# A change to a kernel

A Trainium2 kernel in raw Bass. Each change is traced through the code before it is run; then its result is given, and at the end why.

## The kernel

This version passes the check below. Parts that the changes do not touch are left out, as marked.

~~~python
from contextlib import ExitStack
import concourse.bass as bass
from concourse import mybir
P = 128
F32 = mybir.dt.float32
BF16 = mybir.dt.bfloat16
ALU = mybir.AluOpType
ACT = mybir.ActivationFunctionType
AX_X = mybir.AxisListType.X
HEADS = 16
HD = 8
WIN = 32
HOP = WIN // 2
EPS = 1e-5
SCALE = float(HD) ** -0.5
QUAD = 32
HQ = QUAD // HD
# ... lines 18 to 58 stand in the diff
    FF = f_w1.shape[1]
    NF = FF // P
    TPB = L // P
    T = B * TPB
    assert C == P == HEADS * HD and NF * P == 512
    HOP_T = NW * HOP
    assert (L - P) // P * HOP_T + (NW - 1) * HOP + WIN <= L
    with ExitStack() as ctx:
        def sb(name, shape, dt=F32):
            return ctx.enter_context(nc.sbuf_tensor(name, shape, dt))
        def sem(name):
            return ctx.enter_context(nc.semaphore(name))
        xw = sb("xw", [P, T, C])
        xs = [sb(f"x{i}", [P, T, C]) for i in range(5)]
        wqkv_a, wout_a = sb("wqkv_a", [P, 3 * C]), sb("wout_a", [P, C])
        wout_one = sb("wout_one", [P, HQ, C])
        wqkv_b, wout_b = sb("wqkv_b", [P, 3 * C]), sb("wout_b", [P, C])
        w1, w2 = sb("w1", [P, FF]), sb("w2", [P, NF, C])
        BIAS = [("a_qkv", a_bqkv, 3 * C), ("a_out", a_bout, C), ("f1", f_b1, FF), ("f2", f_b2, C),
                ("b_qkv", b_bqkv, 3 * C), ("b_out", b_bout, C)]
        nb = sum(n for _, _, n in BIAS)
        PARTS = 3
# ... lines 81 to 83 left out
        bias = sb("bias", [PARTS, nb], BF16)
        bias_up = sb("bias_up", [PARTS * NF, P], BF16)
        chunk_of = sb("chunk_of", [PARTS * NF, NF, P], BF16)
        at, bias_at = 0, {}
        for name, _, n in BIAS:
# ... lines 89 to 106 stand in the diff
        k_a = sb("k_a", [P, 2, NW, C])
# ... lines 108 to 114 stand in the diff
        e_sum_a = sb("e_sum_a", [P, NW])
        e_inv_a = sb("e_inv_a", [P, 2, NW])
        e_diag = sb("e_diag", [P, 2, NW, HEADS, HD])
        eT = sb("eT", [P, 2, NW, P])
        o_a = sb("o_a", [P, 2, NW * GROUPS, HD])
        o_turned = sb("o_turned", [P, 2, HQ, NW * GROUPS, HD])
        hT = {k: sb(f"hT_{k}", [P, 2, NF, P]) for k in ("f1", "f2")}
# ... lines 122 to 141 stand in the diff
        x_in = sem("x_in")
        w_in = {k: sem(f"w_{k}_in") for k in ("a_qkv", "a_out", "f", "b")}
        bias_in = sem("bias_in")
        bias_steps, bias_parts_ready, bias_ready = (
            sem("bias_steps"), sem("bias_parts_ready"), sem("bias_ready"))
        chunks_ready = sem("chunks_ready")
        const_steps, scalars_ready = sem("const_steps"), sem("scalars_ready")
        ident_ready, masks_ready = sem("ident_ready"), sem("masks_ready")
# ... lines 150 to 157 stand in the diff
        x_ready = [x_in] + [sem(f"x{i}_ready") for i in range(1, 5)]
        qkv_psum_a, qk_ready_a, v_ready_a = sem("qkv_psum_a"), sem("qk_ready_a"), sem("v_ready_a")
        gram_psum, gram_ready, gram_own_ready = sem("gram_psum"), sem("gram_ready"), sem("gram_own_ready")
        logit_ready, logit_max_ready, logit_low_ready = (
            sem("logit_ready"), sem("logit_max_ready"), sem("logit_low_ready"))
        e_ready_a, e_sum_ready_a, e_inv_ready_a = sem("e_ready_a"), sem("e_sum_ready_a"), sem("e_inv_ready_a")
        e_diag_ready, eT_psum, eT_ready = sem("e_diag_ready"), sem("eT_psum"), sem("eT_ready")
        o_psum, o_ready, o_turned_ready = sem("o_psum"), sem("o_ready"), sem("o_turned_ready")
        w_out_ready = sem("w_out_ready")
        y_psum = {k: sem(f"y_psum_{k}") for k in LN}
        h_psum = {k: sem(f"h_psum_{k}") for k in ("f1", "f2")}
        h_ready = {k: sem(f"h_ready_{k}") for k in ("f1", "f2")}
        qkv_psum_b, qkv_ready_b = sem("qkv_psum_b"), sem("qkv_ready_b")
        qk_ready_own, pv_ready_own = sem("qk_ready_own"), sem("pv_ready_own")
        qk_ready_pool, pv_ready_pool = sem("qk_ready_pool"), sem("pv_ready_pool")
        s_ready_own, s_ready_pool = sem("s_ready_own"), sem("s_ready_pool")
        s_max_ready, s_low_ready, p_ready = sem("s_max_ready"), sem("s_low_ready"), sem("p_ready")
        p_sum_ready, p_inv_ready = sem("p_sum_ready"), sem("p_inv_ready")
        c_ready_own, c_ready_pool = sem("c_ready_own"), sem("c_ready_pool")
        c_ready, cT_psum, cT_ready = sem("c_ready"), sem("cT_psum"), sem("cT_ready")
        out_stored = sem("out_stored")
        LN_IN = {"a": None, "f1": 1, "b": 2, "f2": 3}
# ... lines 180 to 193 stand in the diff
            def load_windows(first, last, done):
                for b in range(B):
                    lo, hi = max(first, b * TPB), min(last, (b + 1) * TPB)
                    if lo >= hi:
                        continue
                    for n in range(NW):
                        at = (lo - b * TPB) * HOP_T + n * HOP
                        src = x[b, at:at + WIN, :]
                        src = bass.AP(src.tensor, src.offset, [[C, WIN], [HOP_T * C, hi - lo], [1, C]])
                        sp.dma_start(xw[WIN * n:WIN * (n + 1), lo:hi, :], src).then_inc(done, 16)
            load_windows(0, n_early, xw_in[0])
            sp.dma_start(wqkv_a[:, :], a_wqkv).then_inc(w_in["a_qkv"], 16)
            load_windows(n_early, T, xw_in[1])
            sp.wait_ge(bias_parts_ready, 1)
            up_rows = slice(bias_at["f1"].start // P, bias_at["f1"].stop // P)
            for k in range(PARTS):
                sp.dma_start(bias[k:k + 1, :].rearrange("a (r n) -> a r n", n=P),
                              bias_part[:, k, :]).then_inc(bias_ready, 16)
                sp.dma_start(bias_up[NF * k:NF * (k + 1), :], bias_part[up_rows, k, :]).then_inc(bias_ready, 16)
            sp.dma_start(wout_a[:, :], a_wout).then_inc(w_in["a_out"], 16)
            for j in range(GROUPS):
                sp.dma_start(xs[0][P // GROUPS * j:P // GROUPS * (j + 1), :, :], x_rows[j]).then_inc(x_in, 16)
            sp.dma_start(w1[:, :], f_w1).then_inc(w_in["f"], 16)
# ... lines 217 to 227 stand in the diff
            nc.gpsimd.memset(ident[:, :], 0.0).then_inc(const_steps, 1)
# ... lines 229 to 237 stand in the diff
            nc.gpsimd.affine_select(out=head_mask[:, :, :], in_=head_mask[:, :, :], compare_op=ALU.is_ge,
                                    fill=0.0, base=0, pattern=[[-HD, HEADS], [0, HD]],
                                    channel_multiplier=1).then_inc(const_steps, 1)
            pool.wait_ge(const_steps, 3)
            nc.gpsimd.affine_select(out=head_mask[:, :, :], in_=head_mask[:, :, :], compare_op=ALU.is_ge,
                                    fill=0.0, base=HD - 1, pattern=[[HD, HEADS], [0, HD]],
                                    channel_multiplier=-1).then_inc(const_steps, 1)
            for k in range(PARTS):
                pool.wait_ge(chunks_ready, k + 1)
# ... lines 247 to 270 stand in the diff
                nc.gpsimd.tensor_tensor(gram_own[:, t.half], gram[:, t.half],
                                        quad_mask[:, :, :].unsqueeze(1).broadcast_to([P, NW, HQ, HD]),
                                        ALU.mult).then_inc(gram_own_ready, 1)
            def a_spread(t):
                wait(pool, e_ready_a, t.n + 1)
                wait(pool, eT_psum, t.n - 1)
                nc.gpsimd.tensor_tensor(
                    e_diag[:, t.half],
                    e_a[:, t.half].unsqueeze(2).broadcast_to([P, NW, HEADS, HD]),
                    head_mask[:, :, :].unsqueeze(1).broadcast_to([P, NW, HEADS, HD]),
                    ALU.mult).then_inc(e_diag_ready, 1)
# ... lines 282 to 294 stand in the diff
            for name, b, n in BIAS:
                act.dma_start(bias32[at // P:(at + n) // P, :], b.rearrange("(a n) -> a n", n=P)
                              ).then_inc(bias_in, 16)
                at += n
            act.wait_ge(const_steps, 4)
            for g in range(P // QUAD):
                rows = slice(QUAD * g, QUAD * (g + 1))
                last = nc.scalar.activation(quad_mask[rows, :, :], head_mask[rows, HQ * g:HQ * (g + 1), :],
# ... lines 303 to 314 stand in the diff
                wait(act, reader, t.n - 1)
                nc.scalar.activation(xnT[k][:, t.half, :], psum, ACT.Copy).then_inc(xnT_ready[k], 1)
            def a_turn(t):
                copy_xnT("a", t, ps_in[:, 3 * C:4 * C], qkv_psum_a)
# ... lines 319 to 325 stand in the diff
                    rows = slice(WIN * n, WIN * (n + 1))
                    last = nc.scalar.activation(k_a[rows, t.half, n, :], ps_in[rows, C:2 * C], ACT.Copy)
                last.then_inc(qk_ready_a, 1)
                wait(act, o_psum, t.n - 1)
                nc.scalar.activation(vT_a[:, t.half, :], ps_in[:, 2 * C:3 * C], ACT.Copy
                                     ).then_inc(v_ready_a, 1)
# ... lines 332 to 338 stand in the diff
                                                pg[rows, :, rows], ACT.Copy)
                last.then_inc(gram_ready, 1)
            def a_exp(t):
                wait(act, logit_low_ready, t.n + 1)
                wait(act, e_inv_ready_a, t.n - 1)
                wait(act, e_diag_ready, t.n - 1)
                nc.scalar.activation(e_a[:, t.half], logit_low[:, t.half], ACT.Exp, scale=SCALE
                                     ).then_inc(e_ready_a, 1)
# ... lines 347 to 353 stand in the diff
            def turn(k):
                return lambda t: copy_xnT(k, t, ps_f[k][:, 0:P], h_psum[k])
            def up(k):
                def run(t):
                    wait(act, h_psum[k], t.n + 1)
                    wait(act, y_psum[k], t.n - 1)
                    nc.scalar.activation(hT[k][:, t.half].rearrange("p k c -> p (k c)"), ps_f[k][:, :],
# ... lines 361 to 371 stand in the diff
                wait(act, c_ready, t.n - 1)
                nc.scalar.activation(p_b[:, t.half], s_low[:, t.half], ACT.Exp, scale=SCALE
                                     ).then_inc(p_ready, 1)
# ... lines 375 to 390 stand in the diff
            src = bias32
            for k in range(PARTS):
                last = nc.vector.tensor_copy(bias_part[:, k, :], src[:, :])
                if k < PARTS - 1:
                    last.then_inc(bias_steps, 1)
                    dve.wait_ge(bias_steps, steps + 1)
                    nc.vector.tensor_tensor(bias_rest[:, :], src[:, :], bias_part[:, k, :],
                                            ALU.subtract).then_inc(bias_steps, 1)
                    steps += 2
# ... lines 400 to 423 stand in the diff
                nc.vector.tensor_tensor(wout_one[:, :, :], wout_a[:, :].unsqueeze(1).broadcast_to([P, HQ, C]),
                                        quad_mask[:, :, 0:1].broadcast_to([P, HQ, C]), ALU.mult
# ... lines 426 to 450 stand in the diff
                h = t.half
                wait(dve, e_ready_a, t.n + 1)
                nc.vector.tensor_reduce(e_sum_a[:, :], e_a[:, h], AX_X, ALU.add).then_inc(e_sum_ready_a, 1)
# ... lines 454 to 460 stand in the diff
                wait(dve, o_turned_ready, t.n - 1)
                nc.vector.tensor_tensor(
                    o_a[:, t.half].rearrange("p (j n) c -> p n j c", n=NW),
                    ps_out[:, 0:P].rearrange("p (n j c) -> p n j c", n=NW, j=GROUPS),
                    e_inv_a[:, t.half, :].unsqueeze(2).unsqueeze(3).broadcast_to([P, NW, GROUPS, HD]),
                    ALU.mult).then_inc(o_ready, 1)
            def a_turn_out(t):
                wait(dve, o_ready, t.n + 1)
                wait(dve, y_psum["a"], t.n - 1)
                nc.vector.transpose(o_turned[:, t.half].rearrange("p h m d -> p m h d"),
                                    o_a[:, t.half].unsqueeze(2).broadcast_to([P, NW * GROUPS, HQ, HD])
                                    ).then_inc(o_turned_ready, 1)
            def a_project(t):
                add_residual("a", t, 0, 1, ps_out[:, C:2 * C])
            def down(k):
                return lambda t: add_residual(k, t, *FFN[k], ps_f[k][:, 0:C])
# ... lines 477 to 483 stand in the diff
                    wait(dve, made, t.n + 1)
                    nc.vector.tensor_reduce(s_b[:, heads, :], qk[:, t.half, heads], AX_X, ALU.add
                                            ).then_inc(ready, 1)
                return run
# ... lines 488 to 504 stand in the diff
                nc.vector.tensor_reduce(p_sum[:, :], p_b[:, t.half], AX_X, ALU.add).then_inc(p_sum_ready, 1)
            def b_c(heads, made, ready):
                def run(t):
                    wait(dve, made, t.n + 1)
                    nc.vector.tensor_reduce(c_raw[:, heads, :], pv[:, t.half, heads], AX_X, ALU.add
                                            ).then_inc(ready, 1)
                return run
            def b_inv(t):
                wait(dve, p_sum_ready, t.n + 1)
                nc.vector.reciprocal(p_inv[:, :], p_sum[:, :]).then_inc(p_inv_ready, 1)
            def b_scale(t):
                wait(dve, p_inv_ready, t.n + 1)
# ... lines 517 to 538 stand in the diff
            pe.wait_ge(ones_ready, 1)
            def mm(psum, lhsT, rhs, start=False, stop=False):
                return nc.tensor.matmul(psum, lhsT, rhs, start=start, stop=stop)
            def turn_in(k, t, psum):
# ... lines 543 to 549 stand in the diff
            def a_qkv(t):
                wait(pe, xnT_ready["a"], t.n + 1)
                if first(t):
                    pe.wait_ge(w_in["a_qkv"], 16)
                    pe.wait_ge(bias_ready, 16 * 2 * PARTS)
                xT = xnT["a"][:, t.half, :]
                b = bias[:, bias_at["a_qkv"]]
                mm(ps_in[:, 0:2 * C], xT, wqkv_a[:, 0:2 * C], start=True)
                mm(ps_in[:, 0:2 * C], ones[:, :], b[:, 0:2 * C], stop=True)
                mm(ps_in[:, 2 * C:3 * C], wqkv_a[:, 2 * C:3 * C], xT, start=True)
# ... lines 560 to 573 stand in the diff
                wait(pe, eT_ready, t.n + 1)
                wait(pe, v_ready_a, t.n + 1)
                wait(pe, x_ready[1], t.n)
                for n in range(NW):
                    cols = slice(WIN * n, WIN * (n + 1))
                    last = mm(ps_out[:, cols], eT[:, t.half, n, :], vT_a[:, t.half, cols], start=True, stop=True)
                last.then_inc(o_psum, 1)
            def a_project(t):
# ... lines 582 to 585 left out
                for i in range(HQ):
                    mm(ps_out[:, C:2 * C], o_turned[:, t.half, i].rearrange("p m d -> p (m d)"),
                       wout_one[:, i, :], start=i == 0)
                mm(ps_out[:, C:2 * C], ones[:, :], bias[:, bias_at["a_out"]], stop=True
                   ).then_inc(y_psum["a"], 1)
            def turn(k):
                def run(t):
                    wait(pe, x_ready[FFN[k][1]], t.n)
                    turn_in(k, t, ps_f[k][:, 0:P])
                return run
            def up(k):
                def run(t):
                    if first(t):
                        pe.wait_ge(w_in["f"], 32)
                        pe.wait_ge(chunks_ready, 1 + PARTS)
                    wait(pe, xnT_ready[k], t.n + 1)
                    mm(ps_f[k][:, :], bias_up[:, :], chunk_of[:, :, :].rearrange("r i n -> r (i n)"), start=True)
                    for i in range(NF):
                        cols = slice(P * i, P * (i + 1))
                        last = mm(ps_f[k][:, cols], w1[:, cols], xnT[k][:, t.half, :], stop=i == NF - 1)
                    last.then_inc(h_psum[k], 1)
                return run
            def down(k):
                def run(t):
                    wait(pe, h_ready[k], t.n + 1)
                    for i in range(NF):
                        mm(ps_f[k][:, 0:C], hT[k][:, t.half, i, :], w2[:, i, :], start=i == 0)
# ... lines 613 to 637 stand in the diff
                         "b_turn_out": b_turn_out, "b_project": b_project})
_INS = ["L0_attn_a_x", "L0_attn_a_W_qkv", "L0_attn_a_b_qkv", "L0_attn_a_W_out", "L0_attn_a_b_out",
        "L0_attn_b_W_qkv", "L0_attn_b_b_qkv", "L0_attn_b_W_out", "L0_attn_b_b_out",
        "L0_ffn_w1", "L0_ffn_b1", "L0_ffn_w2", "L0_ffn_b2"]
def kernel(**inputs):
# ... lines 643 to 653 left out
    shape = inputs["L0_attn_a_x"].shape
# ... lines 655 to 658 left out
~~~

## The check

Each version is built for the chip and then run in the instruction-level simulator with its race detector on. The run must end, and the outputs must be finite and agree with the reference within bounds. A version can fail by a data race, a semaphore race, a deadlock, NaN or inf, wrong values, a read of memory that it has not written, or a refusal by the build. The simulator fills memory that was never written with NaN and refuses most reads of bytes that still belong to an earlier tile.

## Change 1, to the kernel above

~~~diff
--- before.py
+++ after.py
@@ -18,41 +18,34 @@
 ROWS_PER_WIN = WIN
 NW = P // ROWS_PER_WIN
 GROUPS = WIN // HD
-STEP = [("b_xn", 5), ("a_gram", 2), ("b_max", 6), ("a_sums", 3), ("b_softmax", 6), ("b_project", 7),
-        ("f1_xn", 4), ("a_stats", 0), ("f2_stats", 7), ("a_context", 3), ("b_pv", 6), ("b_turn", 5),
-        ("a_xn", 1), ("f2_norm", 7), ("b_sums", 6), ("a_turn_out", 3), ("f1_turn", 4), ("f2_xn", 8),
-        ("b_qkv", 5), ("a_logits", 2), ("a_turn", 1), ("b_c_own", 6), ("b_pv_pool", 6), ("b_inv", 6),
-        ("b_qk", 5), ("f2_turn", 8), ("f1_up", 4), ("f2_up", 8), ("b_c_pool", 6), ("a_project", 3),
-        ("b_s_own", 5), ("b_qk_pool", 5), ("f1_down", 4), ("f1_stats", 3), ("b_scale", 6),
-        ("b_stats", 4), ("a_norm", 0), ("a_exp", 2), ("f1_norm", 3), ("b_norm", 4), ("b_s_pool", 5),
-        ("a_qkv", 1), ("b_turn_out", 6), ("f2_down", 8), ("a_spread", 2), ("ln", 0)]
-LAG = max(d for _, d in STEP)
 LN = ("a", "f1", "b", "f2")
-LN_LAG = {k: dict(STEP)[k + "_norm"] for k in LN}
+LEAD = {"a_stats": 0.0, "a_norm": 1.0}
+FRONT = {"a_xn": 0.0, "a_turn": 0.6, "a_qkv": 1.4, "a_gram": 4.5, "a_logits": 6.5, "a_exp": 7.5,
+         "a_spread": 8.0, "a_sums": 9.0, "a_context": 11.0, "a_turn_out": 12.0, "a_project": 13.0,
+         "f1_stats": 14.5, "f1_norm": 15.0, "f1_xn": 15.5, "f1_turn": 17.0, "f1_up": 18.0, "f1_down": 20.5}
+BACK = {"b_stats": 0.0, "b_norm": 0.5, "b_xn": 1.0, "b_turn": 2.5, "b_qkv": 3.5, "b_qk": 5.0, "b_qk_pool": 5.0, "b_s_own": 6.5, "b_s_pool": 8.0,
+        "b_max": 8.5, "b_softmax": 9.0, "b_sums": 10.5, "b_pv": 10.0, "b_pv_pool": 10.0, "b_inv": 11.0, "b_c_own": 12.0,
+        "b_c_pool": 13.5, "b_scale": 14.0, "b_turn_out": 14.5, "b_project": 15.0, "f2_stats": 16.0, "f2_norm": 16.5,
+        "f2_xn": 17.0, "f2_turn": 18.5, "f2_up": 19.5, "f2_down": 22.0}
+LEAD_BEGIN = [-6.0] * 2 + [2.0] * 6 + [14.0] * 8
+FRONT_BEGIN = [9.0 * t for t in range(16)]
+BACK_BEGIN = [24.0 + 11.0 * t for t in range(16)]
+CHAINS = (LEAD_BEGIN, LEAD), (FRONT_BEGIN, FRONT), (BACK_BEGIN, BACK)
 OWN_QK, POOL_QK = slice(0, 5), slice(5, HEADS)
 OWN_PV, POOL_PV = slice(0, 5), slice(5, HEADS)
 class Tile:
-    def __init__(self, n, half):
-        self.n, self.half = n, half
+    def __init__(self, n):
+        self.n, self.half = n, n % 2
 def wait(eng, sem, count):
-    if isinstance(count, int) and count <= 0:
-        return
-    eng.wait_ge(sem, count)
-def walk(eng, tiles, stages):
-    def at(s):
-        for name, lag in STEP:
-            if name in stages and 0 <= s - lag < tiles + (max(LN_LAG.values()) if name == "ln" else 0):
-                stages[name](Tile(s - lag, (s - lag) % 2))
-    begin = LAG + 2
-    for s in range(begin):
-        at(s)
-    with eng.Fori(0, (tiles - begin) // 2) as pair:
-        for odd in range(2):
-            for name, lag in STEP:
-                if name in stages:
-                    stages[name](Tile(pair * 2 + (begin + odd - lag), (begin + odd - lag) % 2))
-    for s in range(begin + (tiles - begin) // 2 * 2, tiles + LAG):
-        at(s)
+    if count > 0:
+        eng.wait_ge(sem, count)
+def walk(tiles, stages):
+    places = []
+    for name in stages:
+        begin, place = next((b, p) for b, p in CHAINS if name in p)
+        places += [(begin[t] + place[name], t, name) for t in range(tiles)]
+    for _, t, name in sorted(places):
+        stages[name](Tile(t))
 def hybrid_block(nc, x, a_wqkv, a_bqkv, a_wout, a_bout, b_wqkv, b_bqkv, b_wout, b_bout,
                  f_w1, f_b1, f_w2, f_b2, out):
     B, L, C = x.shape
@@ -89,18 +82,15 @@
             bias_at[name] = slice(at, at + n)
             at += n
         ones = sb("ones", [PARTS, P], BF16)
-        wait_carrier = sb("wait_carrier", [P, len(LN)])
-        minus_one, minus_half, eps = (
-            sb(name, [P, len(LN)]) for name in ("minus_one", "minus_half", "eps"))
+        minus_half = sb("minus_half", [P, T])
         ident = sb("ident", [P, P])
         head_mask = sb("head_mask", [P, HEADS, HD])
         quad_mask = sb("quad_mask", [P, HQ, HD])
         sums = {k: sb(f"sums_{k}", [P, 2, 6]) for k in LN}
-        mv = sb("mv", [P, 2, len(LN), 2])
-        spread = sb("spread", [P, 2, len(LN)])
-        minus = sb("minus", [P, 2, len(LN)])
-        rstd = sb("rstd", [P, 2, len(LN)])
-        shift = sb("shift", [P, 2, len(LN)])
+        slots = {k: T if k == "a" else 2 for k in LN}
+        mv = {k: sb(f"mv_{k}", [P, slots[k], 2]) for k in LN}
+        spread, rstd, shift = (
+            {k: sb(f"{name}_{k}", [P, slots[k]]) for k in LN} for name in ("spread", "rstd", "shift"))
         xn = {k: sb(f"xn_{k}", [P, 2, C]) for k in LN}
         xnT = {k: sb(f"xnT_{k}", [P, 2, P]) for k in LN}
         q_a = sb("q_a", [P, 2, C])
@@ -108,7 +98,6 @@
         vT_a = sb("vT_a", [P, 2, P])
         gram = sb("gram", [P, 2, NW, HQ, HD])
         gram_own = sb("gram_own", [P, 2, NW, HQ, HD])
-        logit = sb("logit", [P, NW, HD])
         logit_max = sb("logit_max", [P, NW])
         logit_low = sb("logit_low", [P, 2, NW, HD])
         e_a = sb("e_a", [P, 2, NW, HD])
@@ -122,20 +111,22 @@
         qkv_b = sb("qkv_b", [P, 2, HEADS, 3, HD])
         qk = sb("qk", [P, 2, HEADS, HEADS, HD])
         pv = sb("pv", [P, 2, HEADS, HD, HEADS])
-        s_b = sb("s_b", [P, HEADS, HEADS])
         s_max = sb("s_max", [P, HEADS])
         s_low = sb("s_low", [P, 2, HEADS, HEADS])
         p_b = sb("p_b", [P, 2, HEADS, HEADS])
         p_sum = sb("p_sum", [P, HEADS])
         p_inv = sb("p_inv", [P, HEADS])
-        c_raw = sb("c_raw", [P, HEADS, HD])
         c_b = sb("c_b", [P, 2, HEADS, HD])
         cT_b = sb("cT_b", [P, 2, P])
         def bank(name):
             return ctx.enter_context(nc.psum_tensor(name, [P, 512], F32))
-        ps_in, ps_gram, ps_eT, ps_out = bank("ps_in"), bank("ps_gram"), bank("ps_eT"), bank("ps_out")
+        ps_in, ps_mix, ps_out = bank("ps_in"), bank("ps_mix"), bank("ps_out")
         ps_f = {k: bank(f"ps_{k}") for k in ("f1", "f2")}
-        ps_b_in, ps_b_out = bank("ps_b_in"), bank("ps_b_out")
+        ps_b = [bank(f"ps_b_{h}") for h in range(2)]
+        ps_dve = bank("ps_dve")
+        s_b = ps_dve[:, 0:HEADS * HEADS].rearrange("p (h g) -> p h g", g=HEADS)
+        c_raw = ps_dve[:, 2 * C:3 * C].rearrange("p (h d) -> p h d", d=HD)
+        logit = ps_dve[:, 3 * C:3 * C + NW * HD].rearrange("p (n e) -> p n e", e=HD)
         n_early = 2
         xw_in = [sem("xw_first_in"), sem("xw_rest_in")]
         windows_loads = [16 * NW, 16 * NW * B]
@@ -150,8 +141,8 @@
         zeros_ready, ones_ready = sem("zeros_ready"), sem("ones_ready")
         ln_sums = {k: sem(f"ln_sums_{k}") for k in LN}
         ln_mv = {k: sem(f"ln_mv_{k}") for k in LN}
-        mv_zeros_ready = sem("mv_zeros_ready")
-        ln_spread, ln_rstd, ln_ready = sem("ln_spread"), sem("ln_rstd"), sem("ln_ready")
+        ln_spread, ln_rstd, ln_ready = (
+            {k: sem(f"{name}_{k}") for k in LN} for name in ("ln_spread", "ln_rstd", "ln_ready"))
         xn_ready = {k: sem(f"xn_ready_{k}") for k in LN}
         xnT_psum = {k: sem(f"xnT_psum_{k}") for k in LN}
         xnT_ready = {k: sem(f"xnT_ready_{k}") for k in LN}
@@ -180,14 +171,18 @@
         FFN = {"f1": (1, 2), "f2": (3, 4)}
         x_rows = x.rearrange("b (i m j) c -> j m (b i) c", j=GROUPS, m=P // GROUPS)
         out_rows = out.rearrange("b (i m j) c -> (b i) j m c", j=GROUPS, m=P // GROUPS)
-        def q_times_k(t, heads):
+        def qkv_psum(t, part):
+            return ps_b[t.half][:, 0:3 * C].rearrange("p (h s d) -> p h s d", s=3, d=HD)[:, :, part, :]
+        def q_times_k(t, heads, k):
             shape = [P, heads.stop - heads.start, HEADS, HD]
-            return (qkv_b[:, t.half, :, 1, :].unsqueeze(1).broadcast_to(shape),
+            return (k.unsqueeze(1).broadcast_to(shape),
                     qkv_b[:, t.half, heads, 0, :].unsqueeze(2).broadcast_to(shape))
-        def v_times_p(t, heads):
+        def v_times_p(t, heads, v):
             shape = [P, heads.stop - heads.start, HD, HEADS]
-            return (qkv_b[:, t.half, :, 2, :].rearrange("p h d -> p d h").unsqueeze(1).broadcast_to(shape),
+            return (v.rearrange("p h d -> p d h").unsqueeze(1).broadcast_to(shape),
                     p_b[:, t.half, heads, :].unsqueeze(2).broadcast_to(shape))
+        A_BATCHES = [range(0, n_early), range(n_early, T // 2), range(T // 2, T)]
+        batch_of = [i for i, batch in enumerate(A_BATCHES) for _ in batch]
         block = ctx.enter_context(nc.Block())
         @block.sync
         def _(sp):
@@ -217,11 +212,9 @@
             sp.dma_start(w2[:, :, :], f_w2.rearrange("(k p) c -> p k c", p=P)).then_inc(w_in["f"], 16)
             sp.dma_start(wqkv_b[:, :], b_wqkv).then_inc(w_in["b"], 16)
             sp.dma_start(wout_b[:, :], b_wout).then_inc(w_in["b"], 16)
-            def store(t):
-                wait(sp, x_ready[4], t.n + 1)
-                sp.dma_start(out_rows[t.n], xs[4][:, t.n, :]).then_inc(out_stored, 16)
-            with sp.Fori(0, T) as t:
-                store(Tile(t, None))
+            for t in range(T):
+                sp.wait_ge(x_ready[4], t + 1)
+                sp.dma_start(out_rows[t], xs[4][:, t, :]).then_inc(out_stored, 16)
             sp.wait_ge(out_stored, 16 * T)
         @block.gpsimd
         def _(pool):
@@ -229,9 +222,7 @@
             nc.gpsimd.memset(head_mask[:, :, :], 1.0).then_inc(const_steps, 1)
             nc.gpsimd.memset(ones[:, :], 1.0).then_inc(ones_ready, 1)
             nc.gpsimd.memset(chunk_of[:, :, :], 0.0).then_inc(chunks_ready, 1)
-            nc.gpsimd.memset(minus_one[:, :], -1.0).then_inc(scalars_ready, 1)
             nc.gpsimd.memset(minus_half[:, :], -0.5).then_inc(scalars_ready, 1)
-            nc.gpsimd.memset(eps[:, :], EPS).then_inc(scalars_ready, 1)
             pool.wait_ge(const_steps, 2)
             nc.gpsimd.affine_select(out=ident[:, :], in_=ident[:, :], compare_op=ALU.not_equal, fill=1.0,
                                     base=0, pattern=[[-1, P]], channel_multiplier=1).then_inc(ident_ready, 1)
@@ -247,24 +238,37 @@
                 nc.gpsimd.affine_select(out=chunk_of[:, :, :], in_=chunk_of[:, :, :],
                                         compare_op=ALU.not_equal, fill=1.0, base=-NF * k,
                                         pattern=[[-1, NF], [0, P]], channel_multiplier=1).then_inc(chunks_ready, 1)
-            pool.wait_ge(scalars_ready, 3)
-            pool.wait_ge(mv_zeros_ready, 1)
+            pool.wait_ge(scalars_ready, 1)
             pool.wait_ge(masks_ready, 1)
-            def ln(s):
-                def tile_count(k, more):
-                    count = s.n - LN_LAG[k] + more
-                    return min(count, T) if isinstance(count, int) else count
-                h = s.half
-                for k in LN:
-                    wait(pool, ln_mv[k], tile_count(k, 1))
-                    wait(pool, xn_ready[k], tile_count(k, -1))
-                nc.gpsimd.tensor_tensor(spread[:, h], mv[:, h, :, 1], eps[:, :], ALU.add).then_inc(ln_spread, 1)
-                nc.gpsimd.tensor_tensor(minus[:, h], mv[:, h, :, 0], minus_one[:, :], ALU.mult)
-                wait(pool, ln_spread, s.n + 1)
-                nc.gpsimd.tensor_tensor(rstd[:, h], spread[:, h], minus_half[:, :], ALU.pow
-                                        ).then_inc(ln_rstd, 1)
-                wait(pool, ln_rstd, s.n + 1)
-                nc.gpsimd.tensor_tensor(shift[:, h], minus[:, h], rstd[:, h], ALU.mult).then_inc(ln_ready, 1)
+            def scales(k, at, done):
+                n = at.stop - at.start
+                nc.gpsimd.tensor_scalar(spread[k][:, at], mv[k][:, at, 1], EPS, 1.0, ALU.add, ALU.mult
+                                        ).then_inc(ln_spread[k], 1)
+                pool.wait_ge(ln_spread[k], done)
+                nc.gpsimd.tensor_tensor(rstd[k][:, at], spread[k][:, at], minus_half[:, 0:n], ALU.pow
+                                        ).then_inc(ln_rstd[k], 1)
+                pool.wait_ge(ln_rstd[k], done if n == 1 else (done + 1) // 2)
+                if n == 1:
+                    nc.gpsimd.tensor_scalar(shift[k][:, at], mv[k][:, at, 0], -1.0, rstd[k][:, at],
+                                            ALU.mult, ALU.mult).then_inc(ln_ready[k], 1)
+                else:
+                    nc.gpsimd.tensor_tensor(spread[k][:, at], mv[k][:, at, 0], rstd[k][:, at], ALU.mult
+                                            ).then_inc(ln_spread[k], 1)
+                    pool.wait_ge(ln_spread[k], done + 1)
+                    nc.gpsimd.tensor_scalar(shift[k][:, at], spread[k][:, at], -1.0, 1.0,
+                                            ALU.mult, ALU.mult).then_inc(ln_ready[k], 1)
+            def a_norm(t):
+                batch = A_BATCHES[batch_of[t.n]]
+                if t.n != batch.start:
+                    return
+                pool.wait_ge(ln_mv["a"], batch.stop)
+                scales("a", slice(batch.start, batch.stop), 2 * batch_of[t.n] + 1)
+            def norm(k):
+                def run(t):
+                    wait(pool, ln_mv[k], t.n + 1)
+                    wait(pool, xn_ready[k], t.n - 1)
+                    scales(k, slice(t.half, t.half + 1), t.n + 1)
+                return run
             def a_logits(t):
                 wait(pool, gram_ready, t.n + 1)
                 wait(pool, logit_ready, t.n - 1)
@@ -282,13 +286,16 @@
             def b_qk_pool(t):
                 wait(pool, qkv_ready_b, t.n + 1)
                 wait(pool, s_ready_pool, t.n - 1)
-                nc.gpsimd.tensor_tensor(qk[:, t.half, POOL_QK], *q_times_k(t, POOL_QK), ALU.mult).then_inc(qk_ready_pool, 1)
+                nc.gpsimd.tensor_tensor(qk[:, t.half, POOL_QK], *q_times_k(t, POOL_QK, qkv_b[:, t.half, :, 1, :]),
+                                        ALU.mult).then_inc(qk_ready_pool, 1)
             def b_pv_pool(t):
                 wait(pool, p_ready, t.n + 1)
                 wait(pool, c_ready_pool, t.n - 1)
-                nc.gpsimd.tensor_tensor(pv[:, t.half, POOL_PV], *v_times_p(t, POOL_PV), ALU.mult).then_inc(pv_ready_pool, 1)
-            walk(pool, T, {"ln": ln, "a_logits": a_logits, "a_spread": a_spread,
-                           "b_qk_pool": b_qk_pool, "b_pv_pool": b_pv_pool})
+                nc.gpsimd.tensor_tensor(pv[:, t.half, POOL_PV], *v_times_p(t, POOL_PV, qkv_b[:, t.half, :, 2, :]),
+                                        ALU.mult).then_inc(pv_ready_pool, 1)
+            walk(T, {"a_norm": a_norm, "a_logits": a_logits, "a_spread": a_spread, "f1_norm": norm("f1"),
+                     "b_norm": norm("b"), "b_qk_pool": b_qk_pool, "b_pv_pool": b_pv_pool,
+                     "f2_norm": norm("f2")})
         @block.scalar
         def _(act):
             at = 0
@@ -303,12 +310,11 @@
                                             ACT.Copy)
             last.then_inc(masks_ready, 1)
             def normalise(k, t):
-                src = xw if k == "a" else xs[LN_IN[k]]
-                i, h = LN.index(k), (t.half + LN_LAG[k]) % 2
-                wait(act, ln_ready, t.n + LN_LAG[k] + 1)
+                src, i = (xw, t.n) if k == "a" else (xs[LN_IN[k]], t.half)
+                act.wait_ge(ln_ready[k], batch_of[t.n] + 1 if k == "a" else t.n + 1)
                 wait(act, xnT_psum[k], t.n - 1)
                 nc.scalar.activation(xn[k][:, t.half, :], src[:, t.n, :], ACT.Identity,
-                                     bias=shift[:, h, i:i + 1], scale=rstd[:, h, i:i + 1]
+                                     bias=shift[k][:, i:i + 1], scale=rstd[k][:, i:i + 1]
                                      ).then_inc(xn_ready[k], 1)
             def copy_xnT(k, t, psum, reader):
                 wait(act, xnT_psum[k], t.n + 1)
@@ -319,7 +325,7 @@
             def a_qkv(t):
                 wait(act, qkv_psum_a, t.n + 1)
                 wait(act, gram_psum, t.n - 1)
-                if isinstance(t.n, int) and t.n == 0:
+                if t.n == 0:
                     act.wait_ge(zeros_ready, 1)
                 nc.scalar.activation(q_a[:, t.half, :], ps_in[:, 0:C], ACT.Copy)
                 for n in range(NW):
@@ -332,7 +338,7 @@
             def a_gram(t):
                 wait(act, gram_psum, t.n + 1)
                 wait(act, gram_own_ready, t.n - 1)
-                pg = ps_gram[:, :].rearrange("p (n c) -> p n c", n=NW)
+                pg = ps_mix[:, :].rearrange("p (n c) -> p n c", n=NW)
                 for g in range(P // QUAD):
                     rows = slice(QUAD * g, QUAD * (g + 1))
                     last = nc.scalar.activation(gram[rows, t.half].rearrange("p n h e -> p n (h e)"),
@@ -347,7 +353,7 @@
             def a_spread(t):
                 wait(act, eT_psum, t.n + 1)
                 wait(act, o_psum, t.n - 1)
-                nc.scalar.activation(eT[:, t.half].rearrange("p n c -> p (n c)"), ps_eT[:, :], ACT.Copy
+                nc.scalar.activation(eT[:, t.half].rearrange("p n c -> p (n c)"), ps_mix[:, :], ACT.Copy
                                      ).then_inc(eT_ready, 1)
             def norm(k):
                 return lambda t: normalise(k, t)
@@ -361,11 +367,11 @@
                                          ACT.Gelu).then_inc(h_ready[k], 1)
                 return run
             def b_turn(t):
-                copy_xnT("b", t, ps_b_in[:, 3 * C:4 * C], qkv_psum_b)
+                copy_xnT("b", t, ps_b[t.half][:, 3 * C:4 * C], qkv_psum_b)
             def b_qkv(t):
                 wait(act, qkv_psum_b, t.n + 1)
                 wait(act, c_ready, t.n - 1)
-                nc.scalar.activation(qkv_b[:, t.half].rearrange("p h s d -> p (h s d)"), ps_b_in[:, 0:3 * C],
+                nc.scalar.activation(qkv_b[:, t.half].rearrange("p h s d -> p (h s d)"), ps_b[t.half][:, 0:3 * C],
                                      ACT.Copy).then_inc(qkv_ready_b, 1)
             def b_softmax(t):
                 wait(act, s_low_ready, t.n + 1)
@@ -375,16 +381,15 @@
             def b_turn_out(t):
                 wait(act, cT_psum, t.n + 1)
                 wait(act, y_psum["b"], t.n - 1)
-                nc.scalar.activation(cT_b[:, t.half, :], ps_b_out[:, C:2 * C], ACT.Copy
+                nc.scalar.activation(cT_b[:, t.half, :], ps_b[t.half][:, 3 * C:4 * C], ACT.Copy
                                      ).then_inc(cT_ready, 1)
-            walk(act, T, {"a_xn": norm("a"), "a_turn": a_turn, "a_qkv": a_qkv, "a_gram": a_gram,
-                          "a_exp": a_exp, "a_spread": a_spread, "f1_xn": norm("f1"), "f1_turn": turn("f1"),
-                          "f1_up": up("f1"), "f2_xn": norm("f2"), "f2_turn": turn("f2"), "f2_up": up("f2"),
-                          "b_xn": norm("b"), "b_turn": b_turn, "b_qkv": b_qkv, "b_softmax": b_softmax,
-                          "b_turn_out": b_turn_out})
+            walk(T, {"a_xn": norm("a"), "a_turn": a_turn, "a_qkv": a_qkv, "a_gram": a_gram,
+                     "a_exp": a_exp, "a_spread": a_spread, "f1_xn": norm("f1"), "f1_turn": turn("f1"),
+                     "f1_up": up("f1"), "f2_xn": norm("f2"), "f2_turn": turn("f2"), "f2_up": up("f2"),
+                     "b_xn": norm("b"), "b_turn": b_turn, "b_qkv": b_qkv, "b_softmax": b_softmax,
+                     "b_turn_out": b_turn_out})
         @block.vector
         def _(dve):
-            nc.vector.memset(mv[:, :, :, :], 0.0).then_inc(mv_zeros_ready, 1)
             nc.vector.memset(k_a[:, :, :, :], 0.0).then_inc(zeros_ready, 1)
             dve.wait_ge(bias_in, 16 * len(BIAS))
             steps = 0
@@ -400,24 +405,19 @@
                     dve.wait_ge(bias_steps, steps)
                     src = bias_rest
             last.then_inc(bias_parts_ready, 1)
-            def alone(eng):
-                eng.wait_ge(zeros_ready, 1)
-            def statistics(k, t):
-                src = xw if k == "a" else xs[LN_IN[k]]
-                if k != "a":
-                    alone(dve)
-                    wait(dve, x_ready[LN_IN[k]], t.n + 1)
-                elif isinstance(t.n, int) and t.n in (0, n_early):
-                    i = int(t.n > 0)
-                    dve.wait_ge(xw_in[i], windows_loads[i])
-                nc.vector.bn_stats(sums[k][:, t.half, :], src[:, t.n, :]).then_inc(ln_sums[k], 1)
-            def aggregate(k, t):
-                step = t.n + LN_LAG[k]
-                wait(dve, ln_ready, step - 1)
-                wait(dve, ln_sums[k], t.n + 1)
-                i = LN.index(k)
-                nc.vector.memset(wait_carrier[:, i:i + 1], 0.0)
-                nc.vector.bn_aggr(mv[:, (t.half + LN_LAG[k]) % 2, i, :], sums[k][:, t.half, :]).then_inc(ln_mv[k], 1)
+            def stats(k):
+                def run(t):
+                    src, i = (xw, t.n) if k == "a" else (xs[LN_IN[k]], t.half)
+                    if k != "a":
+                        dve.wait_ge(x_ready[LN_IN[k]], t.n + 1)
+                        wait(dve, ln_ready[k], t.n - 1)
+                    elif t.n in (0, n_early):
+                        early = int(t.n > 0)
+                        dve.wait_ge(xw_in[early], windows_loads[early])
+                    nc.vector.bn_stats(sums[k][:, t.half, :], src[:, t.n, :]).then_inc(ln_sums[k], 1)
+                    dve.wait_ge(ln_sums[k], t.n + 1)
+                    nc.vector.bn_aggr(mv[k][:, i, :], sums[k][:, t.half, :]).then_inc(ln_mv[k], 1)
+                return run
             def split_w_out():
                 dve.wait_ge(w_in["a_out"], 16)
                 dve.wait_ge(masks_ready, 1)
@@ -426,25 +426,21 @@
                                         ).then_inc(w_out_ready, 1)
             def add_residual(k, t, src, dst, psum):
                 wait(dve, y_psum[k], t.n + 1)
-                if k == "a" and isinstance(t.n, int) and t.n == 0:
+                if k == "a" and t.n == 0:
                     dve.wait_ge(x_in, 16 * GROUPS)
                 nc.vector.tensor_tensor(xs[dst][:, t.n, :], psum, xs[src][:, t.n, :], ALU.add
                                         ).then_inc(x_ready[dst], 1)
-            def stats(k):
-                return lambda t: statistics(k, t)
-            def norm(k):
-                return lambda t: aggregate(k, t)
             def a_logits(t):
                 h = t.half
                 wait(dve, gram_own_ready, t.n + 1)
-                nc.vector.tensor_reduce(logit[:, :, :], gram_own[:, h].rearrange("p n h e -> p n e h"),
+                nc.vector.tensor_reduce(logit, gram_own[:, h].rearrange("p n h e -> p n e h"),
                                         AX_X, ALU.add).then_inc(logit_ready, 1)
                 wait(dve, logit_ready, t.n + 1)
-                nc.vector.tensor_reduce(logit_max[:, :], logit[:, :, :], AX_X, ALU.max
+                nc.vector.tensor_reduce(logit_max[:, :], logit, AX_X, ALU.max
                                         ).then_inc(logit_max_ready, 1)
                 wait(dve, logit_max_ready, t.n + 1)
                 wait(dve, e_ready_a, t.n - 1)
-                nc.vector.tensor_tensor(logit_low[:, h], logit[:, :, :],
+                nc.vector.tensor_tensor(logit_low[:, h], logit,
                                         logit_max[:, :].unsqueeze(2).broadcast_to([P, NW, HD]),
                                         ALU.subtract).then_inc(logit_low_ready, 1)
             def a_sums(t):
@@ -454,7 +450,7 @@
                 wait(dve, e_sum_ready_a, t.n + 1)
                 nc.vector.reciprocal(e_inv_a[:, h, :], e_sum_a[:, :]).then_inc(e_inv_ready_a, 1)
             def a_context(t):
-                if isinstance(t.n, int) and t.n == 0:
+                if t.n == 0:
                     split_w_out()
                 wait(dve, o_psum, t.n + 1)
                 wait(dve, e_inv_ready_a, t.n + 1)
@@ -477,7 +473,7 @@
             def b_qk(t):
                 wait(dve, qkv_ready_b, t.n + 1)
                 wait(dve, s_ready_own, t.n - 1)
-                nc.vector.tensor_tensor(qk[:, t.half, OWN_QK], *q_times_k(t, OWN_QK), ALU.mult
+                nc.vector.tensor_tensor(qk[:, t.half, OWN_QK], *q_times_k(t, OWN_QK, qkv_psum(t, 1)), ALU.mult
                                         ).then_inc(qk_ready_own, 1)
             def b_s(heads, made, ready):
                 def run(t):
@@ -488,17 +484,17 @@
             def b_max(t):
                 wait(dve, s_ready_own, t.n + 1)
                 wait(dve, s_ready_pool, t.n + 1)
-                nc.vector.tensor_reduce(s_max[:, :], s_b[:, :, :], AX_X, ALU.max).then_inc(s_max_ready, 1)
+                nc.vector.tensor_reduce(s_max[:, :], s_b, AX_X, ALU.max).then_inc(s_max_ready, 1)
             def b_softmax(t):
                 wait(dve, s_max_ready, t.n + 1)
                 wait(dve, p_ready, t.n - 1)
-                nc.vector.tensor_tensor(s_low[:, t.half], s_b[:, :, :],
+                nc.vector.tensor_tensor(s_low[:, t.half], s_b,
                                         s_max[:, :].unsqueeze(2).broadcast_to([P, HEADS, HEADS]),
                                         ALU.subtract).then_inc(s_low_ready, 1)
             def b_pv(t):
                 wait(dve, p_ready, t.n + 1)
                 wait(dve, c_ready_own, t.n - 1)
-                nc.vector.tensor_tensor(pv[:, t.half, OWN_PV], *v_times_p(t, OWN_PV), ALU.mult
+                nc.vector.tensor_tensor(pv[:, t.half, OWN_PV], *v_times_p(t, OWN_PV, qkv_psum(t, 2)), ALU.mult
                                         ).then_inc(pv_ready_own, 1)
             def b_sums(t):
                 wait(dve, p_ready, t.n + 1)
@@ -517,22 +513,21 @@
                 wait(dve, c_ready_own, t.n + 1)
                 wait(dve, c_ready_pool, t.n + 1)
                 wait(dve, cT_psum, t.n - 1)
-                nc.vector.tensor_tensor(c_b[:, t.half], c_raw[:, :, :],
+                nc.vector.tensor_tensor(c_b[:, t.half], c_raw,
                                         p_inv[:, :].unsqueeze(2).broadcast_to([P, HEADS, HD]),
                                         ALU.mult).then_inc(c_ready, 1)
             def b_project(t):
-                add_residual("b", t, 2, 3, ps_b_out[:, 0:C])
-            walk(dve, T, {"a_norm": norm("a"), "a_logits": a_logits, "a_sums": a_sums,
-                          "a_context": a_context, "a_turn_out": a_turn_out, "a_project": a_project,
-                          "f1_norm": norm("f1"), "f1_down": down("f1"), "f2_norm": norm("f2"),
-                          "f2_down": down("f2"), "b_norm": norm("b"), "b_project": b_project,
-                          "a_stats": stats("a"), "f1_stats": stats("f1"), "b_stats": stats("b"),
-                          "f2_stats": stats("f2"),
-                          "b_qk": b_qk, "b_s_own": b_s(OWN_QK, qk_ready_own, s_ready_own),
-                          "b_s_pool": b_s(POOL_QK, qk_ready_pool, s_ready_pool), "b_max": b_max,
-                          "b_softmax": b_softmax, "b_sums": b_sums, "b_inv": b_inv, "b_pv": b_pv,
-                          "b_c_own": b_c(OWN_PV, pv_ready_own, c_ready_own),
-                          "b_c_pool": b_c(POOL_PV, pv_ready_pool, c_ready_pool), "b_scale": b_scale})
+                add_residual("b", t, 2, 3, ps_b[t.half][:, 0:C])
+            walk(T, {"a_stats": stats("a"), "a_logits": a_logits, "a_sums": a_sums,
+                     "a_context": a_context, "a_turn_out": a_turn_out, "a_project": a_project,
+                     "f1_stats": stats("f1"), "f1_down": down("f1"),
+                     "b_stats": stats("b"), "b_project": b_project,
+                     "f2_stats": stats("f2"), "f2_down": down("f2"),
+                     "b_qk": b_qk, "b_s_own": b_s(OWN_QK, qk_ready_own, s_ready_own),
+                     "b_s_pool": b_s(POOL_QK, qk_ready_pool, s_ready_pool), "b_max": b_max,
+                     "b_softmax": b_softmax, "b_sums": b_sums, "b_inv": b_inv, "b_pv": b_pv,
+                     "b_c_own": b_c(OWN_PV, pv_ready_own, c_ready_own),
+                     "b_c_pool": b_c(POOL_PV, pv_ready_pool, c_ready_pool), "b_scale": b_scale})
         @block.tensor
         def _(pe):
             pe.wait_ge(ident_ready, 1)
@@ -543,7 +538,7 @@
                 wait(pe, xn_ready[k], t.n + 1)
                 nc.tensor.transpose(psum, xn[k][:, t.half, :], ident[:, :]).then_inc(xnT_psum[k], 1)
             def first(t):
-                return isinstance(t.n, int) and t.n == 0
+                return t.n == 0
             def a_turn(t):
                 wait(pe, v_ready_a, t.n)
                 turn_in("a", t, ps_in[:, 3 * C:4 * C])
@@ -560,14 +555,13 @@
                 mm(ps_in[:, 2 * C:3 * C], b[:, 2 * C:3 * C], ones[:, :], stop=True).then_inc(qkv_psum_a, 1)
             def a_gram(t):
                 wait(pe, qk_ready_a, t.n + 1)
-                wait(pe, gram_ready, t.n)
-                mm(ps_gram[:, :], q_a[:, t.half, :], k_a[:, t.half].rearrange("p n c -> p (n c)"),
+                wait(pe, eT_ready, t.n)
+                mm(ps_mix[:, :], q_a[:, t.half, :], k_a[:, t.half].rearrange("p n c -> p (n c)"),
                    start=True, stop=True).then_inc(gram_psum, 1)
             def a_spread(t):
                 wait(pe, e_diag_ready, t.n + 1)
-                wait(pe, eT_ready, t.n)
                 for n in range(NW):
-                    last = nc.tensor.transpose(ps_eT[:, P * n:P * (n + 1)],
+                    last = nc.tensor.transpose(ps_mix[:, P * n:P * (n + 1)],
                                                e_diag[:, t.half, n].rearrange("p h e -> p (h e)"), ident[:, :])
                 last.then_inc(eT_psum, 1)
             def a_context(t):
@@ -613,25 +607,24 @@
                     mm(ps_f[k][:, 0:C], ones[:, :], bias[:, bias_at["f2"]], stop=True).then_inc(y_psum[k], 1)
                 return run
             def b_turn(t):
-                wait(pe, qkv_ready_b, t.n)
-                turn_in("b", t, ps_b_in[:, 3 * C:4 * C])
+                wait(pe, x_ready[3], t.n - 1)
+                turn_in("b", t, ps_b[t.half][:, 3 * C:4 * C])
             def b_qkv(t):
                 if first(t):
                     pe.wait_ge(w_in["b"], 32)
                 wait(pe, xnT_ready["b"], t.n + 1)
-                mm(ps_b_in[:, 0:3 * C], xnT["b"][:, t.half, :], wqkv_b[:, :], start=True)
-                mm(ps_b_in[:, 0:3 * C], ones[:, :], bias[:, bias_at["b_qkv"]], stop=True
+                mm(ps_b[t.half][:, 0:3 * C], xnT["b"][:, t.half, :], wqkv_b[:, :], start=True)
+                mm(ps_b[t.half][:, 0:3 * C], ones[:, :], bias[:, bias_at["b_qkv"]], stop=True
                    ).then_inc(qkv_psum_b, 1)
             def b_turn_out(t):
                 wait(pe, c_ready, t.n + 1)
-                wait(pe, x_ready[3], t.n)
-                nc.tensor.transpose(ps_b_out[:, C:2 * C], c_b[:, t.half].rearrange("p h d -> p (h d)"),
+                nc.tensor.transpose(ps_b[t.half][:, 3 * C:4 * C], c_b[:, t.half].rearrange("p h d -> p (h d)"),
                                     ident[:, :]).then_inc(cT_psum, 1)
             def b_project(t):
                 wait(pe, cT_ready, t.n + 1)
-                mm(ps_b_out[:, 0:C], cT_b[:, t.half, :], wout_b[:, :], start=True)
-                mm(ps_b_out[:, 0:C], ones[:, :], bias[:, bias_at["b_out"]], stop=True).then_inc(y_psum["b"], 1)
-            walk(pe, T, {"a_turn": a_turn, "a_qkv": a_qkv, "a_gram": a_gram, "a_spread": a_spread,
+                mm(ps_b[t.half][:, 0:C], cT_b[:, t.half, :], wout_b[:, :], start=True)
+                mm(ps_b[t.half][:, 0:C], ones[:, :], bias[:, bias_at["b_out"]], stop=True).then_inc(y_psum["b"], 1)
+            walk(T, {"a_turn": a_turn, "a_qkv": a_qkv, "a_gram": a_gram, "a_spread": a_spread,
                          "a_context": a_context, "a_project": a_project, "f1_turn": turn("f1"),
                          "f1_up": up("f1"), "f1_down": down("f1"), "f2_turn": turn("f2"), "f2_up": up("f2"),
                          "f2_down": down("f2"), "b_turn": b_turn, "b_qkv": b_qkv,
~~~

### Trace

1. Hunks in diff order.
- Schedule: `STEP`, `LAG` and `LN_LAG` go; `LEAD`, `FRONT`, `BACK` and begin lists of 16 come; `walk` is fully unrolled and `wait` takes ints.
- SBUF: `wait_carrier`, `minus_one`, `eps`, `minus`, `logit`, `s_b` and `c_raw` go; `mv`, `spread`, `rstd` and `shift` become per-k (T slots for "a", else 2).
- PSUM: `ps_mix` replaces `ps_gram` and `ps_eT`; `ps_b[0..1]` replaces `ps_b_in` and `ps_b_out`; `ps_dve` holds `s_b`, `c_raw`, `logit`.
- Semaphores: `ln_spread`, `ln_rstd`, `ln_ready` per k; `mv_zeros_ready` gone.
- Helpers: `q_times_k` and `v_times_p` take k or v; `A_BATCHES` added. Sync: the store loop is unrolled.
- Pool: `scales`, `a_norm`, `norm`. ACT: new waits in `normalise`, new banks. DVE: `stats` merges two stages; K and V are read from PSUM. PE: waits changed in `a_gram`, `a_spread`, `b_turn`, `b_turn_out`.

2. Schedule. Every engine sorts its stages by (place, t, name), one global order. Deadlock is excluded if each wait's producer has a smaller key, or the same stage key on another engine without a cycle.
- FRONT: `a_gram`(t) at 9t+4.5 needs `eT_ready` >= t, made by `a_spread`(t-1) at 9t-1. `a_context`(t) at 9t+11 needs `x_ready[1]` >= t, from `a_project`(t-1) at 9t+4. `f1_turn`(t) at 9t+17 needs `f1_down`(t-1) at 9t+11.5. All earlier.
- BACK: `b_stats`(t) at 24+11t needs `f1_down`(t) at 9t+20.5; smaller for t=0 (20.5 < 24) and t=15 (155.5 < 189). `b_turn`(t) at offset 2.5 needs `b_project`(t-2) at 15-22 = -7. `f2_turn` at 18.5 needs `f2_down`(t-1) at 11. `b_qkv` needs `b_scale`(t-2) at -8.
- Ties such as `b_pv` and `b_pv_pool` at 10.0 have no dependency on each other.
The lists of 16 entries fit T=16, and `A_BATCHES` 0:2, 2:8, 8:16 matches `[-6.0]*2 + [2.0]*6 + [14.0]*8`. The shape itself is in left-out lines, so T=16 is read off those lists.

3. Lead chain. Can the batch waits hang? `a_norm`(0) at -5 waits `ln_mv["a"]` >= 2; DVE runs `a_stats`(0), (1) at -6. `a_norm`(2) at 3 waits 8, from tiles 2..7 at place 2. `a_norm`(8) at 15 waits 16, tiles 8..15 at 14. `a_stats`(2) waits `xw_in[1]`, whose DMAs precede `sp.wait_ge(bias_parts_ready, 1)`, and that semaphore comes from DVE before its walk. Readers: `a_xn`(2) at 18 and `a_xn`(8) at 72 wait `ln_ready["a"]` >= 2 and 3. No cycle.

4. Semaphore counts in `scales`. Batch i passes done = 2i+1. The first op raises `ln_spread["a"]` to 2i+1; `ln_rstd` wait is (2i+2)//2 = i+1; the second spread write raises to 2i+2 and the wait is done+1 = 2i+2. For i=0,1,2: 1/1/2, 3/2/4, 5/3/6. For n==1, done = t+1 on spread and rstd, one increment each per tile. Only Pool increments these, in a chain with a wait on each, so no ambiguous wait. Batch sizes 2, 6, 8 never take the n==1 branch. `spread` is overwritten after `ln_rstd` shows the pow has read it.

5. Slot reuse of the statistics. For k != "a", `bn_aggr` writes `mv[k][:, half]` after `wait(dve, ln_ready[k], t.n - 1)`. For t=2 that is 1, tile 0's shift op, the last reader of `mv`; the earlier reader was waited through `ln_spread`. `rstd` and `shift` are rewritten after `xn_ready[k]` >= t-1, tile t-2's reader. The zeroing of `mv` is gone: is anything read unwritten? The batch ops read only slots already counted by `ln_mv`, so no. `minus_half` [P, 16] is memset whole and `scalars_ready` is now awaited at 1. The arithmetic is (var+EPS)^-0.5 and -mean*rstd, as before.

6. `ps_mix`. PE writes gram (whole bank), ACT reads four times, PE transposes into it, ACT reads whole. Does the dropped `eT_ready` wait in PE `a_spread` leave a hole? PE `a_gram`(t) earlier in the same queue already waits `eT_ready` >= t. The gram read ends at `gram_ready`; then Pool `gram_own_ready`, DVE `logit_low_ready`, ACT `e_ready_a`, Pool `e_diag_ready`, and PE waits `e_diag_ready` >= t+1. The removed `gram_ready` wait is implied by `eT_ready`. The bank changes hands only over semaphores.

7. `ps_b[half]`, the most shared bank. Sequence for tile t: PE transpose to 384:512; ACT copy (`xnT_ready`); PE qkv to 0:384, which waits for that; ACT copies to `qkv_b` (`qkv_ready_b`); DVE `b_qk` reads K after `qkv_ready_b` >= t+1, so ACT is out of the bank. DVE `b_pv` reads V. PE `b_turn_out` rewrites 384:512 after `c_ready` >= t+1, and c comes after `c_ready_own`, after `pv_ready_own`, so the V read is over. ACT reads cT; PE `b_project` waits `cT_ready`; DVE reads after `y_psum["b"]`. Tile t+2 enters by `wait(pe, x_ready[3], t.n - 1)`, for t=2 value 1, tile 0's residual. Does `start=True` in `b_project` lose K or V? The Trainium skill's PSUM page says it clears bits and not data over the bank, and by then nothing needs K or V; it overwrites 0:128 only, whose q was already copied.

8. Legality. The PSUM page says VectorE may take one tensor input from PSUM. `b_qk`: K from PSUM, q from `qkv_b`. `b_pv`: V from PSUM, `p_b` SBUF. `s_b` with `s_max`, `c_raw` with `p_inv`, `logit` with `logit_max`: one PSUM input each. All fp32. Pool must not touch PSUM: its two calls pass `qkv_b[...]` and SBUF `gram_own`, `e_a`; clean. Banks: in, mix, out, f1, f2, b_0, b_1, dve = 8 of 8.

9. `ps_dve`. Columns 0:256, 256:384, 384:384+32 (NW=4, HD=8) are disjoint, and only DVE uses the bank. Single buffering: `b_s_own`(t+1) at offset 17.5 waits `qk_ready_own` >= t+2, made by DVE `b_qk`(t+1) at 16, issued after `b_softmax`(t) at 9.0, so that read is over; `c_raw` next write at 23 waits `pv_ready_own` >= t+2, made by DVE `b_pv`(t+1) at 21, issued after `b_scale` at 14. Reads after writes wait on `s_ready_*`, `c_ready_*`, `logit_ready`.

10. Remaining DVE waits. `alone` and `wait_carrier` go; `bn_aggr` now waits `ln_sums` >= t+1 directly, and the same wait in tile t+1, on a `bn_stats` issued after `bn_aggr`(t), shows `bn_aggr`(t) done before tile t+2 reuses the `sums` slot. `k_a` zeros are still awaited by ACT at t=0. The two-slot buffers `e_diag`, `eT`, `o_a`, `hT`, `c_b` and `s_low` keep count t-1 waits, so order changes cannot overrun them. Output stores wait `x_ready[4]` >= t+1.

11. Weighing. No fault survived. The riskiest new access is DVE reading K and V in `ps_b[t.half]`, closed by `qkv_ready_b` before, `c_ready` before `b_turn_out`, and `x_ready[3]` >= t-1 before reuse. Residual risk is in left-out lines and builder checks. The forecast is a pass.

Verdict before the run: it passes the check (chance of passing: 88 in 100).

### Result

The version passed the check.

## Why change 1 passed

A near version deadlocked:

~~~text
DeadlockException: Deadlock detected!
simulate(): machine quiescent with 38 timeline(s) still parked — deadlock:
  core 0 I-155: parked on SemWait { wait: SyncWait { sync_type: semaphore, id: 122, ant_name: Some("ln_mv_a"), wait_mode: sem_ge_imm, wait_value: Some(8), wait_reg: None }, receive_overhead_ns: 35 }
  core 0 I-1682: parked on SemWait { wait: SyncWait { sync_type: semaphore, id: 159, ant_name: Some("gram_own_ready"), wait_mode: sem_ge_imm, wait_value: Some(2), wait_reg: None }, receive_overhead_ns: 7 }
[cut]
~~~

From that version to this one:

~~~diff
--- before.py
+++ after.py
@@ -20,5 +20,6 @@
 GROUPS = WIN // HD
 LN = ("a", "f1", "b", "f2")
-FRONT = {"a_stats": -6.0, "a_norm": -5.0, "a_xn": 0.0, "a_turn": 0.6, "a_qkv": 1.4, "a_gram": 4.5, "a_logits": 6.5, "a_exp": 7.5,
+LEAD = {"a_stats": 0.0, "a_norm": 1.0}
+FRONT = {"a_xn": 0.0, "a_turn": 0.6, "a_qkv": 1.4, "a_gram": 4.5, "a_logits": 6.5, "a_exp": 7.5,
          "a_spread": 8.0, "a_sums": 9.0, "a_context": 11.0, "a_turn_out": 12.0, "a_project": 13.0,
          "f1_stats": 14.5, "f1_norm": 15.0, "f1_xn": 15.5, "f1_turn": 17.0, "f1_up": 18.0, "f1_down": 20.5}
@@ -27,6 +28,8 @@
         "b_c_pool": 13.5, "b_scale": 14.0, "b_turn_out": 14.5, "b_project": 15.0, "f2_stats": 16.0, "f2_norm": 16.5,
         "f2_xn": 17.0, "f2_turn": 18.5, "f2_up": 19.5, "f2_down": 22.0}
+LEAD_BEGIN = [-6.0] * 2 + [2.0] * 6 + [14.0] * 8
 FRONT_BEGIN = [9.0 * t for t in range(16)]
 BACK_BEGIN = [24.0 + 11.0 * t for t in range(16)]
+CHAINS = (LEAD_BEGIN, LEAD), (FRONT_BEGIN, FRONT), (BACK_BEGIN, BACK)
 OWN_QK, POOL_QK = slice(0, 5), slice(5, HEADS)
 OWN_PV, POOL_PV = slice(0, 5), slice(5, HEADS)
@@ -40,5 +43,5 @@
     places = []
     for name in stages:
-        begin, place = (FRONT_BEGIN, FRONT) if name in FRONT else (BACK_BEGIN, BACK)
+        begin, place = next((b, p) for b, p in CHAINS if name in p)
         places += [(begin[t] + place[name], t, name) for t in range(tiles)]
     for _, t, name in sorted(places):
~~~

The place where it could most easily have broken is the Pool wait `pool.wait_ge(ln_mv["a"], batch.stop)`, which needs a whole batch of DVE `a_stats` behind one `a_norm`.

In the near version `a_stats` and `a_norm` sat in `FRONT`, at 9t-6 and 9t-5. Pool met `a_norm`(2) at 13 and needed `ln_mv_a` at 8, whose last increment is `a_stats`(7) at 57. DVE had run `a_stats`(2) at 12, then met `a_logits`(1) at 15.5, which waits for `gram_own_ready` at 2. Pool makes that in its own `a_logits`(1), also at 15.5, behind the parked `a_norm`(2). The two parked waits in the message, `ln_mv_a` 8 and `gram_own_ready` 2, match this cycle; the message does not name the engines.

`LEAD_BEGIN = [-6.0] * 2 + [2.0] * 6 + [14.0] * 8` keeps it right. All six `a_stats` of the second batch stand at 2 and `a_norm`(2) at 3; the last eight stand at 14 and `a_norm`(8) at 15. `CHAINS` lets `walk` find these places.

The rule comes from the code: each engine issues its stages in sorted order, so no producer of a batch wait may stand, on its own engine, behind a wait that depends on work issued after the batch wait. Placing the batch wait after every producer in the one global order, as `LEAD_BEGIN` does, ensures this when the other waits also point to earlier places. The runs are the simulator's; none is shown on a chip.

The trace in hindsight. The forecast was right. Step 3 decided it: it computed `a_norm`(2) at 3 against `a_stats` 2..7 at 2, and `a_norm`(8) at 15 against 14, which is exactly what the near version lacked. Recounted, the keys of step 2, the 1/1/2, 3/2/4 and 5/3/6 counts of step 4, the eight banks of step 8 and the 17.5 and 23 of step 9 all agree with the code. Step 7 is loose where it says of columns 0:128 only that their q was already copied: by the `(h s d)` layout in `qkv_psum` they also hold K and V of heads 0 to 4, and `b_project` may overwrite them because, as the step says, nothing needs K or V by then. Step 2 said openly that T=16 was read off the lists, since the shape is left out; the pass is consistent with that. The pass also settles, for the simulator only, the residual doubt of step 11 about left-out lines and builder checks.

To carry over. When a kernel's per-engine schedule is re-sorted and one stage waits for a whole batch of another engine's tiles, compute the place of the batch's last producer and check that nothing before it on its engine depends on work behind the waiting stage.
